# A change to a kernel

A Trainium2 kernel in raw Bass. Each change is traced through the code before it is run; then its result is given, and at the end why.

## The inputs

The reference program's inputs, by name, type and shape:

~~~text
L0_attn_x: float32 [4, 1024, 128]
L0_attn_Wq: float32 [128, 128]
L0_attn_Wk: float32 [128, 128]
L0_attn_Wv: float32 [128, 128]
L0_attn_Wo: float32 [128, 128]
L0_attn_bo: float32 [128]
L0_attn_rel_emb: float32 [17]
L0_ffn_W_in: float32 [128, 128]
L0_ffn_b_in: float32 [128]
L0_ffn_W_gate: float32 [128, 8]
L0_ffn_b_gate: float32 [8]
L0_ffn_W1: float32 [8, 128, 512]
L0_ffn_b1: float32 [8, 512]
L0_ffn_W2: float32 [8, 512, 128]
L0_ffn_b2: float32 [8, 128]
L0_ffn_W_out: float32 [128, 128]
L0_ffn_b_out: float32 [128]
~~~

## The kernel

This version passes the check below. Parts that the changes do not touch are left out, as marked.

~~~python
from contextlib import ExitStack
import concourse.bass as bass
from concourse import mybir
F32 = mybir.dt.float32
BF16 = mybir.dt.bfloat16
ALU = mybir.AluOpType
ACT = mybir.ActivationFunctionType
AXX = mybir.AxisListType.X
P = 128
BATCH = 4
SEQ = 1024
TOKENS = BATCH * SEQ
TILES = TOKENS // P
CHUNK = 512
CHUNKS = TOKENS // CHUNK
TPC = CHUNK // P
EXPERTS = 8
HID = 512
HT = HID // P
HEADS = 16
HD = 8
CLIP = 16
GROUPS = HEADS // 4
QT = SEQ // P
BAND = P + CLIP
LN_EPS = 1e-5
MASKED = -1e30
LOWEST = -3e38
SCALE = float(HD) ** -0.5
C_ID, C_SHIFT, C_NEG, C_SEL, C_QLO, C_KLO, C_ONE = 0, 128, 448, 576, 704, 705, 706
C_ALL = 707
def consts():
# ... lines 33 to 42 left out
    c[:, C_ONE] = np.where((r == 24) | (r == 25), -1.0, 0.0)
    return c
def build(nc, x, Wq, Wk, Wv, Wo, bo, rel_emb, W_in, b_in, W_gate, b_gate, W1, b1, W2, b2,
          W_out, b_out, cst, out, phases=("f1", "at", "f2")):
    ctx = ExitStack()
    with ctx:
        def sb(name, shape, dt=F32):
            return ctx.enter_context(nc.sbuf_tensor(name, shape, dt))
        def sem(name):
            return ctx.enter_context(nc.semaphore(name))
        PS = ctx.enter_context(nc.psum_tensor("PS", [P, 8, CHUNK], F32))
        bank = [PS[:, i, :] for i in range(8)]
        X = sb("X", [P, TILES, P])
        C = sb("C", [P, C_ALL])
        ident = C[:, C_ID:C_ID + P]
        ident_bf = sb("ident_bf", [P, P], BF16)
        neg_bf = sb("neg_bf", [P, P], BF16)
        w1_hi, w1_lo = (sb(n, [P, EXPERTS, HID], BF16) for n in ("w1_hi", "w1_lo"))
# ... lines 61 to 77 left out
        def carve():
            at = [0]
            def take(shape, dt=F32, parts=P):
                n = 1
                for s in shape:
                    n *= s
                words = n if dt == F32 else (n + 1) // 2
                v = big[0:parts, at[0]:at[0] + words]
                at[0] += words
                assert at[0] <= 33000, at[0]
                if dt != F32:
                    v = v.bitcast(dt)
                names = " ".join(f"a{i}" for i in range(len(shape)))
                if len(shape) > 1:
                    v = v.rearrange(f"p ({names}) -> p {names}", **{f"a{i}": s for i, s in enumerate(shape)})
                return v
            return take
        take = carve()
        stage = take([4096])
# ... lines 97 to 109 left out
        A = take([BAND])
        D = take([CLIP])
# ... lines 112 to 115 left out
        QF, QB = take([2, SEQ], BF16), take([2, SEQ], BF16)
        Kfull = take([2, CHUNK], BF16)
        KM = take([2, 4, SEQ], BF16)
        T = take([QT, 4, BAND])
        TD = take([QT, 4, P])
        E = take([2, QT, 4, 32], parts=CLIP)
        mxp = take([QT, 4, 3])
        nmax, nmr = take([QT, 4]), take([QT, 4])
        M4 = take([QT, P], BF16)
        PT = take([2, 4, CHUNK])
        vaug = take([QT, HEADS, 32])
        cs = take([CHUNK])
        rexp = take([CHUNK])
# ... lines 129 to 148 left out
        def link(dve, ins):
            chain[0] += 1
            ins.then_inc(s_vc, 1)
            dve.wait_ge(s_vc, chain[0])
        def ffn_semaphores(n):
            return {s: sem(f"ffn{n}_{s}") for s in (
                "stats", "sd", "xn_ready", "tr_full", "xnT_ready", "h_full", "h32_ready", "lg_full", "lg_ready",
                "hi_ready", "lo_ready", "rt_d", "rt_e", "route_ready", "up_full", "mid32_ready", "hi_act", "hi_dve",
                "lo_done", "dn_full", "acc_chain", "rc_ready", "rT_full", "rT_ready", "fa_full", "fa_ready",
                "fb_full", "x_done", "fa_chain")}
        F = {1: ffn_semaphores(1), 2: ffn_semaphores(2)}
# ... lines 160 to 179 left out
        def dve_normalise(dve, xn_ready, tr_full):
            with dve.Fori(0, CHUNKS // 2) as c2:
                for u in range(2):
                    dve.wait_ge(tr_full, c2 * 2 + (u + 1))
                    for k in range(TPC):
                        t = bass.ds(c2 * (2 * TPC) + (u * TPC + k), 1)
                        ins = dve.tensor_scalar(xn[:, u, k, :], X[:, t, :].rearrange("p a d -> p (a d)"), mean[:, t], rstd[:, t],
                                                ALU.subtract, ALU.mult)
                    ins.then_inc(xn_ready, 1)
        def b_steps(i):
            far = max(P * i - CLIP, 0)
            if far + BAND <= CHUNK:
                return [(0, far, True)]
            cut = min(far, CHUNK)
            return [(0, cut, False), (cut, far, True)]
        FILLS = [(i, u, n) for i in range(QT) for n in range(len(b_steps(i))) for u in range(2)]
        B_COUNT = [sum(len(b_steps(m)) for m in range(i)) for i in range(QT)]
        B_PER = sum(len(b_steps(i)) for i in range(QT))
        C_UNITS = [(c, k) for c in range(SEQ // CHUNK) for k in range(TPC * (c + 1))]
        CU = len(C_UNITS)
        def c_events(per_unit):
            ev = []
            for n in range(CU):
                ev += [("S", n, 0), "b", ("S", n, 1)]
                if n:
                    ev.append(("PV", n - 1))
                if n == 4:
                    ev.append(("CS", 0))
                ev.append(("S", n, 2))
                if per_unit == 2 or n % 2:
                    ev.append("b")
                ev.append(("S", n, 3))
                ev += {5: [("N", 0)], 6: [("N2", 0)], 8: [("O", 0)]}.get(n, [])
            return ev
        def slot_plan(g, lead):
            a_own = [[("A", 0, 0)], [("A", 0, 1), ("AD", 0, 0)], [("A", 0, 2), ("AD", 0, 1)],
                     [("A", 0, 3), ("AD", 0, 2)], [("AD", 0, 3)]] if g == 0 else []
            a_next = [[("A", g + 1, 0)], [("A", g + 1, 1), ("AD", g + 1, 0)], [("A", g + 1, 2), ("AD", g + 1, 1)],
                      [("A", g + 1, 3), ("AD", g + 1, 2)], [("AD", g + 1, 3)]] if g < GROUPS - 1 else [[]] * 5
            ev = []
            if lead:
                if g == 0:
                    ev += [("M",)] + a_own[0] + [("M2",)]
                    c = c_events(2)
                    k = c.index(("S", 3, 0))
                    head, rest = [e for e in c[:k] if e != "b"], c[k:]
                    cuts = [c_ for c_ in (0, 4, 8, 12)]
                    for m in range(4):
                        ev += head[cuts[m]:cuts[m] + 4 if m < 3 else len(head)] + a_own[m + 1]
                    ev += rest
                else:
                    ev += [("M",), "b", "b", ("M2",)] + c_events(1)
                ev += [("PV", CU - 1), ("CS", 1)] + a_next[0] + ["b", ("N", 1), "b"] + a_next[1] + [("N2", 1), "b"] \
                    + a_next[2] + [("O", 1), "b"] + a_next[3] + ["b"] + a_next[4]
            else:
                for p in a_own:
                    ev += p
                for k in range(len(FILLS)):
                    ev.append("b")
                    if k >= len(FILLS) - 5:
                        ev += a_next[k - len(FILLS) + 5]
            fills, out_ = list(FILLS), []
            for e in ev:
                if e != "b":
                    out_.append(e)
                elif fills:
                    out_.append(("B",) + fills.pop(0))
            out_ += [("B",) + f_ for f_ in fills]
            if g == 0:
                out_ += [("V", 0), ("V", 1)]
            return out_
        TAIL = [("M",), ("M2",)] + [e for e in c_events(1) if e != "b"] \
            + [("PV", CU - 1), ("CS", 1), ("N", 1), ("N2", 1), ("O", 1)]
        def run_plan(eng, handler):
            def batch(b, first):
                for g in range(GROUPS):
                    lead = not (first and g == 0)
                    pb, pg = (b, g - 1) if g else (b - 1, GROUPS - 1)
                    for ev in slot_plan(g, lead):
                        handler(eng, ev, b, g, pb, pg, first and g == 0, first and g <= 1)
            batch(0, True)
            with eng.Fori(1, BATCH) as b:
                batch(b, False)
            for ev in TAIL:
                handler(eng, ev, BATCH, 0, BATCH - 1, GROUPS - 1, False, False)
        def attention_handlers():
            a = {s_: sem("attn_" + s_) for s_ in (
                "stats", "sd", "xn_ready", "tr_full", "xT_ready", "hi_ready", "lo_ready", "w_loaded", "w_rep", "w_hi",
                "w_lo", "zeroed", "band_chain", "band_ready", "bo_added", "pr_full", "pr_ready", "split_done",
                "part_ready", "k_ready", "v_full", "v_ready", "t_ready", "mx_done", "m_chain", "m4_ready",
                "nm_ready", "mt_full", "mt_done", "td_ready", "s_full", "exp_done", "pv_done", "cs_ready", "den_full",
                "rec_ready", "rexp_ready", "rb_full", "ctxn_ready", "o_full", "x_added", "pool_steps")}
            a["b_full"] = [sem(f"attn_b_full{u}") for u in range(2)]
            a["b_free"] = [sem(f"attn_b_free{u}") for u in range(2)]
            def at_group(pb, pg, per, k):
                return pb * (GROUPS * per) + (pg * per + k)
            def pe_h(pe, ev, b, g, pb, pg, fresh, young):
                kind = ev[0]
                par, ppar = g % 2, pg % 2
                if kind == "A":
                    ag, p = ev[1], ev[2]
                    w_h, w_l = (wq_hi, wq_lo) if p < 2 else (wk_hi, wk_lo)
                    cols = bass.ds(b * SEQ + CHUNK * (p % 2), CHUNK)
                    misc_wait(pe)
                    pe.matmul(bank[7], w_h[:, ag, :], t_hi[:, cols], start=True, stop=False)
                    pe.matmul(bank[7], w_h[:, ag, :], t_lo[:, cols], start=False, stop=False)
                    pe.matmul(bank[7], w_l[:, ag, :], t_hi[:, cols], start=False, stop=True).then_inc(a["pr_full"], 1)
                    misc_used(a["pr_ready"], at_group(b, ag, 4, p + 1))
                elif kind == "V":
                    r = ev[1]
                    misc_wait(pe)
                    for k in range(TPC):
                        tok = bass.ds(b * SEQ + P * (TPC * r + k), P)
                        o = bank[7][:, P * k:P * (k + 1)]
                        pe.matmul(o, t_hi[:, tok], wv_hi, start=(k == 0), stop=False, skip_group_check=True)
                        pe.matmul(o, t_hi[:, tok], wv_lo, start=False, stop=False, skip_group_check=True)
                        ins = pe.matmul(o, t_lo[:, tok], wv_hi, start=False, stop=True, skip_group_check=True)
                    ins.then_inc(a["v_full"], 1)
                    misc_used(a["v_ready"], b * 2 + (r + 1))
                elif kind == "B":
                    i, u, n = ev[1:]
                    if i == 0 and u == 0:
                        pe.wait_ge(a["k_ready"], at_group(b, g, 2, 2))
                        pe.wait_ge(a["split_done"], at_group(b, g, 4, 2))
                    k0, k1, band = b_steps(i)[n]
                    cnt = B_COUNT[i] + n
                    if not (fresh and cnt == 0):
                        pe.wait_ge(a["b_free"][u], at_group(b, g, B_PER, cnt))
                    far = k1 - k0
                    w = BAND if i else P
                    for j in (2 * u, 2 * u + 1):
                        bk = bank[j]
                        qs = slice(P * i, P * (i + 1))
                        if band:
                            pe.matmul(bk[:, far + w - P:far + w], ident_bf[:], neg_bf[:],
                                      start=True, stop=False, skip_group_check=True)
                        if far:
                            ins = pe.matmul(bk[:, 0:far], QF[:, par, qs], KM[:, par, j, k0:k1],
                                            start=not band, stop=True, skip_group_check=True)
                        if band:
                            ins = pe.matmul(bk[:, far:far + w], QB[:, par, qs], KM[:, par, j, k1:k1 + w],
                                            start=False, stop=True, skip_group_check=True)
                    ins.then_inc(a["b_full"][u], 1)
                elif kind in ("M", "M2"):
                    r = 0 if kind == "M" else 1
                    pe.wait_ge(a["m4_ready"], at_group(pb, pg, 1, 1))
                    misc_wait(pe)
                    for k in range(TPC):
                        ins = pe.matmul(bank[7][:, P * k:P * (k + 1)], M4[:, TPC * r + k, :], ident_bf[:],
                                        start=(k == 0), stop=True, skip_group_check=True)
                    ins.then_inc(a["mt_full"], 1)
                    misc_used(a["mt_done"], at_group(pb, pg, 2, r + 1))
                elif kind == "S":
                    n, j = ev[1:]
                    c, kt = C_UNITS[n]
                    off = max(CHUNK * c, P * kt) - CHUNK * c
                    diag = P * kt >= CHUNK * c
                    if kt == 0 and j == 0:
                        pe.wait_ge(a["mt_done"], at_group(pb, pg, 2, c + 1))
                    if diag and j == 0:
                        pe.wait_ge(a["td_ready"], at_group(pb, pg, QT, kt + 1))
                    idx = 4 * n + j
                    bk = bank[4 + idx % 2]
                    if not (young and idx < 2 and pg == 0):
                        pe.wait_ge(a["exp_done"], at_group(pb, pg, 4 * CU, idx - 1))
                    far = off
                    if diag:
                        ins = pe.matmul(bk[:, off:off + P], TD[:, kt, j, :], ident, start=True, stop=True,
                                        is_transpose=True, skip_group_check=True)
                        far = off + P
                    if far < CHUNK:
                        ins = pe.matmul(bk[:, far:], KM[:, ppar, j, P * kt:P * (kt + 1)],
                                        QF[:, ppar, CHUNK * c + far:CHUNK * (c + 1)], start=not diag, stop=True,
                                        skip_group_check=True)
                    nq = P * (kt + 1) - CHUNK * c
                    if 0 <= nq < CHUNK:
                        ins = pe.matmul(bk[96:128, nq:nq + CLIP], E[:, ppar, kt + 1, j, :], ident[0:CLIP, 0:CLIP],
                                        start=False, stop=True, skip_group_check=True)
                    ins.then_inc(a["s_full"], 1)
                elif kind == "PV":
                    n = ev[1]
                    c, kt = C_UNITS[n]
                    off = max(CHUNK * c, P * kt) - CHUNK * c
                    pe.wait_ge(a["exp_done"], at_group(pb, pg, 4 * CU, 4 * n + 4))
                    if n == 0:
                        pe.wait_ge(a["v_ready"], pb * 2 + 2)
                    if kt == 0 and not (young and c == 0 and pg == 0):
                        pe.wait_ge(a["cs_ready"], at_group(pb, pg, 2, c))
                    last = kt == TPC * (c + 1) - 1
                    for j in range(4):
                        ins = pe.matmul(bank[6][32 * j:32 * (j + 1), off:], vaug[:, kt, 4 * pg + j, :],
                                        PT[:, n % 2, j, off:], start=(kt == 0), stop=last,
                                        skip_group_check=True)
                    ins.then_inc(a["pv_done"], 1)
                elif kind == "N":
                    c = ev[1]
                    pe.wait_ge(a["cs_ready"], at_group(pb, pg, 2, c + 1))
                    misc_wait(pe)
                    for k in range(TPC):
                        ins = pe.matmul(bank[7][:, 4 * k:4 * k + 4], cs[:, P * k:P * (k + 1)], sum_rows,
                                        start=(k == 0), stop=True, skip_group_check=True)
                    ins.then_inc(a["den_full"], 1)
                    misc_used(a["rec_ready"], at_group(pb, pg, 2, c + 1))
                elif kind == "N2":
                    c = ev[1]
                    pe.wait_ge(a["rexp_ready"], at_group(pb, pg, 2, c + 1))
                    misc_wait(pe)
                    for k in range(TPC):
                        ins = pe.matmul(bank[7][:, P * k:P * (k + 1)], rexp[:, P * k:P * (k + 1)], ident,
                                        start=(k == 0), stop=True, is_transpose=True, skip_group_check=True)
                    ins.then_inc(a["rb_full"], 1)
                    misc_used(a["ctxn_ready"], at_group(pb, pg, 2, c + 1))
                elif kind == "O":
                    c = ev[1]
                    pe.wait_ge(a["ctxn_ready"], at_group(pb, pg, 2, c + 1))
                    misc_wait(pe)
                    for k in range(TPC):
                        ins = pe.matmul(bank[7][:, P * k:P * (k + 1)], ctxn[:, c, P * k:P * (k + 1)], wo_rep[:, pg, :],
                                        start=(k == 0), stop=True, skip_group_check=True)
                    ins.then_inc(a["o_full"], 1)
                    misc_used(a["x_added"], at_group(pb, pg, 2, c + 1))
            misc = [None]
            def misc_wait(pe):
                if misc[0] is not None:
                    pe.wait_ge(*misc[0])
            def misc_used(sem_, value):
                misc[0] = (sem_, value)
            def act_h(act, ev, b, g, pb, pg, fresh, young):
                kind = ev[0]
                if kind == "A":
                    ag, p = ev[1], ev[2]
                    s = p % 2
                    act.wait_ge(a["pr_full"], at_group(b, ag, 4, p + 1))
                    if not (fresh and ag == 0 and p < 2):
                        act.wait_ge(a["split_done"], at_group(b, ag, 4, p - 1))
                    if p < 2:
                        act.activation(pr_band[:, s, :], bank[7], ACT.Identity, scale=SCALE)
                        act.activation(pr_far[:, s, :], bank[7], ACT.Identity, scale=sq_far).then_inc(a["pr_ready"], 1)
                    else:
                        act.activation(pr_far[:, s, :], bank[7], ACT.Identity).then_inc(a["pr_ready"], 1)
                elif kind == "V":
                    r = ev[1]
                    act.wait_ge(a["v_full"], b * 2 + (r + 1))
                    act.activation(vaug[:, TPC * r:TPC * (r + 1), :, 0:HD].rearrange("p t h d -> p (t h) d"),
                                   bank[7].rearrange("p (th d) -> p th d", d=HD),
                                   ACT.Identity).then_inc(a["v_ready"], 1)
                elif kind == "CS":
                    c = ev[1]
                    act.wait_ge(a["pv_done"], at_group(pb, pg, CU, 4 if c == 0 else CU))
                    if not (young and c == 0 and pg == 0):
                        act.wait_ge(a["ctxn_ready"], at_group(pb, pg, 2, c))
                    act.activation(cs, bank[6], ACT.Identity).then_inc(a["cs_ready"], 1)
                elif kind == "N2":
                    c = ev[1]
                    act.wait_ge(a["rec_ready"], at_group(pb, pg, 2, c + 1))
                    if not (young and c == 0 and pg == 0):
                        act.wait_ge(a["rb_full"], at_group(pb, pg, 2, c))
                    act.activation(rexp.rearrange("p (k r) -> p k r", r=32),
                                   rec.unsqueeze(2).to_broadcast([P, 4 * TPC, 32]),
                                   ACT.Identity).then_inc(a["rexp_ready"], 1)
                elif kind == "S":
                    n, j = ev[1:]
                    c, kt = C_UNITS[n]
                    off = max(CHUNK * c, P * kt) - CHUNK * c
                    if j == 0 and not (young and n < 2 and pg == 0):
                        act.wait_ge(a["pv_done"], at_group(pb, pg, CU, n - 1))
                    idx = 4 * n + j
                    act.wait_ge(a["s_full"], at_group(pb, pg, 4 * CU, idx + 1))
                    act.activation(PT[:, n % 2, j, off:], bank[4 + idx % 2][:, off:],
                                   ACT.Exp).then_inc(a["exp_done"], 1)
            def pool_h(pool, ev, b, g, pb, pg, fresh, young):
                kind = ev[0]
                if kind == "A":
                    ag, p = ev[1], ev[2]
                    pool.wait_ge(a["pr_ready"], at_group(b, ag, 4, p + 1))
                    if not (fresh and ag == 0 and p < 2):
                        pool.wait_ge(a["split_done"], at_group(b, ag, 4, p - 1))
                    pool.sem_inc(a["pool_steps"], 1)
                    s = p % 2
                    if p < 2:
# ... lines 460 to 463 left out
                        pool.wait_ge(a["part_ready"], at_group(b, ag, 4, p + 1))
                        cols, apar = slice(CHUNK * s, CHUNK * (s + 1)), ag % 2
                        pool.tensor_tensor(QF[:, apar, cols], pr_far[:, s, :], part_far[:, s, :], ALU.subtract)
                        pool.tensor_tensor(QB[:, apar, cols], pr_band[:, s, :], part_band[:, s, :],
                                           ALU.subtract).then_inc(a["split_done"], 1)
                    else:
                        pool.tensor_scalar(part_far[:, s, :], pr_far[:, s, :], C[:, C_KLO:C_KLO + 1],
                                           C[:, C_ONE:C_ONE + 1], ALU.mult, ALU.add).then_inc(a["part_ready"], 1)
                        pool.wait_ge(a["part_ready"], at_group(b, ag, 4, p + 1))
                        if not (fresh and ag == 0):
                            pool.wait_ge(a["k_ready"], at_group(b, ag, 2, p - 3))
                        pool.tensor_tensor(Kfull[:, s, :], pr_far[:, s, :], part_far[:, s, :],
                                           ALU.subtract).then_inc(a["split_done"], 1)
                elif kind == "M":
                    pool.wait_ge(a["nm_ready"], at_group(pb, pg, 1, 1))
                    if not (young and pg == 0):
                        pool.wait_ge(a["s_full"], at_group(pb, pg, 4 * CU, 0))
                    for i in range(QT):
                        pool.tensor_tensor(TD[:, i, :, :], T[:, i, :, CLIP:],
                                           nmr[:, i, :].unsqueeze(2).to_broadcast([P, 4, P]),
                                           ALU.add).then_inc(a["td_ready"], 1)
            def band_max(dve, b, g, i):
                lo = 0 if i else CLIP
                for u in range(2):
                    dve.wait_ge(a["b_free"][u], at_group(b, g, B_PER, B_COUNT[i] + len(b_steps(i))))
                dve.tensor_reduce(mxp[:, i, :, 2], T[:, i, :, lo:], AXX, ALU.max).then_inc(a["mx_done"], 1)
            def dve_h(dve, ev, b, g, pb, pg, fresh, young):
                kind = ev[0]
                par, ppar = g % 2, pg % 2
                if kind == "AD":
                    ag, p = ev[1], ev[2]
                    s, apar = p % 2, ag % 2
                    cols = slice(CHUNK * s, CHUNK * (s + 1))
                    if p >= 2:
                        dve.wait_ge(a["split_done"], at_group(b, ag, 4, p + 1))
                        for j in range(4):
                            rows = slice(32 * j, 32 * (j + 1))
                            ins = dve.tensor_copy(KM[rows, apar, j, cols], Kfull[rows, s, :])
                        ins.then_inc(a["k_ready"], 1)
                elif kind == "B":
                    i, u, n = ev[1:]
                    pair = PS[:, 2 * u:2 * u + 2, :]
                    js = slice(2 * u, 2 * u + 2)
                    k0, k1, band = b_steps(i)[n]
                    cnt = B_COUNT[i] + n
                    far = k1 - k0
                    dve.wait_ge(a["b_full"][u], at_group(b, g, B_PER, cnt + 1))
                    if not band:
                        dve.tensor_reduce(mxp[:, i, js, 0], pair[:, :, 0:far], AXX,
                                          ALU.max).then_inc(a["b_free"][u], 1)
                        return
                    lo = 0 if i else CLIP
                    w = BAND - lo
                    if not fresh and u == 0:
                        dve.wait_ge(a["td_ready"], at_group(b, g, QT, i + 1 - QT))
                    if i:
                        dve.tensor_tensor(E[:, par, i, js, CLIP:], pair[0:CLIP, :, far:far + CLIP],
                                          D[0:CLIP, :].unsqueeze(1).to_broadcast([CLIP, 2, CLIP]), ALU.mult)
                    if far:
                        dve.tensor_reduce(mxp[:, i, js, 1], pair[:, :, 0:far], AXX, ALU.max)
                    dve.tensor_tensor(T[:, i, js, lo:], pair[:, :, far:far + w],
                                      A[:, lo:].unsqueeze(1).to_broadcast([P, 2, w]),
                                      ALU.mult).then_inc(a["b_free"][u], 1)
                    if u == 1 and i:
                        band_max(dve, b, g, i - 1)
                    if u == 1 and i == QT - 1:
                        dve.wait_ge(a["b_free"][u], at_group(b, g, B_PER, cnt + 1))
                        band_max(dve, b, g, i)
                elif kind == "M":
                    k = [0]
                    dve.wait_ge(a["mx_done"], at_group(pb, pg, QT, QT))
                    m4v = M4.rearrange("p t (j r) -> p t j r", r=32)
                    def step(ins):
                        k[0] += 1
                        ins.then_inc(a["m_chain"], 1)
                        dve.wait_ge(a["m_chain"], at_group(pb, pg, 3, k[0]))
                    step(dve.tensor_reduce(nmax, mxp, AXX, ALU.max, negate=True))
                    step(dve.tensor_copy(m4v[:, :, :, 24], nmax))
                    step(dve.tensor_tensor(m4v[:, :, :, 25], nmax, m4v[:, :, :, 24], ALU.subtract))
                    dve.sem_inc(a["m4_ready"], 1)
                    dve.tensor_tensor(nmr, m4v[:, :, :, 24], m4v[:, :, :, 25], ALU.add).then_inc(a["nm_ready"], 1)
                elif kind == "M2":
                    for r in range(2):
                        cols = slice(CHUNK * r, CHUNK * (r + 1))
                        dve.wait_ge(a["mt_full"], at_group(pb, pg, 2, r + 1))
                        dve.tensor_tensor(QF[:, ppar, cols], bank[7], QF[:, ppar, cols],
                                          ALU.add).then_inc(a["mt_done"], 1)
                elif kind == "N":
                    c = ev[1]
                    dve.wait_ge(a["den_full"], at_group(pb, pg, 2, c + 1))
                    if not (young and c == 0 and pg == 0):
                        dve.wait_ge(a["rexp_ready"], at_group(pb, pg, 2, c))
                    dve.reciprocal(rec, bank[7][:, 0:4 * TPC]).then_inc(a["rec_ready"], 1)
                elif kind == "N2":
                    c = ev[1]
                    dve.wait_ge(a["rb_full"], at_group(pb, pg, 2, c + 1))
                    dve.tensor_tensor(ctxn[:, c, :], bank[7], cs, ALU.mult).then_inc(a["ctxn_ready"], 1)
                elif kind == "O":
                    c = ev[1]
                    dve.wait_ge(a["o_full"], at_group(pb, pg, 2, c + 1))
                    if not (young and c == 0 and pg == 0):
                        dve.wait_ge(a["x_added"], at_group(pb, pg, 2, c))
                    tiles = bass.ds(pb * QT + TPC * c, TPC)
                    dve.tensor_tensor(X[:, tiles, :], bank[7].rearrange("p (t d) -> p t d", t=TPC), X[:, tiles, :],
                                      ALU.add).then_inc(a["x_added"], 1)
            return a, pe_h, act_h, pool_h, dve_h
        a, pe_h, act_h, pool_h, dve_h = attention_handlers() if "at" in phases else (None,) * 5
        def sp_attention(sp):
            if "f1" in phases:
                sp.wait_ge(F[1]["x_done"], CHUNKS)
            else:
                sp.wait_ge(s_lo, 2)
            for i, w in enumerate((Wq, Wk, Wv)):
                sp.dma_start(wqkv[:, i, :], w).then_inc(a["w_loaded"], 16)
            sp.wait_ge(a["zeroed"], 1)
            for j in range(4):
                sp.dma_start(wo_rep[32 * j:32 * j + HD, :, :],
                             Wo.rearrange("(g j d) n -> j d g n", j=4, d=HD)[j]).then_inc(a["w_loaded"], 16)
        def pool_attention(pool):
            if "f1" in phases:
                pool.wait_ge(F[1]["x_done"], CHUNKS)
            else:
                pool.wait_ge(s_lo, 2)
            pool.memset(wo_rep, 0.0).then_inc(a["zeroed"], 1)
            pool.memset(wq_rep, 0.0)
            pool.memset(wk_rep, 0.0)
            pool.memset(M4, 0.0)
            pool.memset(E, 0.0)
            pool.memset(KM, 0.0)
# ... lines 593 to 603 left out
            with pool.Fori(0, CHUNKS // 2) as c2:
                for u in range(2):
                    pool.wait_ge(a["hi_ready"], c2 * 2 + (u + 1))
                    cols = bass.ds(c2 * (2 * CHUNK) + u * CHUNK, CHUNK)
                    pool.tensor_tensor(t_lo[:, cols], xT32[:, u, :], t_hi[:, cols],
                                       ALU.subtract).then_inc(a["lo_ready"], 1)
            pool.wait_ge(a["band_ready"], 1)
# ... lines 611 to 631 left out
        def pe_attention(pe):
            pe.sem_inc(a["tr_full"], 2)
            with pe.Fori(0, CHUNKS // 2) as c2:
                for u in range(2):
                    c1 = c2 * 2 + (u + 1)
                    pe.wait_ge(a["xT_ready"], c1)
                    pe_transpose_chunk(pe, u, a["xn_ready"], a["tr_full"], c1)
            pe.wait_ge(a["lo_ready"], CHUNKS + 2)
            pe.wait_ge(a["hi_ready"], CHUNKS)
            pe.wait_ge(a["w_lo"], 1)
            pe.wait_ge(a["xT_ready"], CHUNKS + 2)
            run_plan(pe, pe_h)
# ... lines 644 to 677 left out
        def _(sp):
            sp.dma_start(C[:], cst).then_inc(s_w, 16)
            for b in range(BATCH):
                sp.dma_start(X[:, QT * b:QT * (b + 1), :],
                             x[b].rearrange("(t p) d -> p t d", p=P)).then_inc(s_x, 16)
            sp.dma_start(w_in[:], W_in).then_inc(s_w, 16)
# ... lines 684 to 697 left out
            if "at" in phases:
                sp_attention(sp)
            last = F[2] if "f2" in phases else None
            for c in range(CHUNKS):
                if last:
                    sp.wait_ge(last["x_done"], c + 1)
                else:
                    sp.wait_ge(s_in_done, 1)
                b, r = c // 2, c % 2
# ... lines 707 to 709 left out
        N_W = 16 * 11
        def dve_ffn(dve, f, n):
# ... lines 712 to 738 left out
            with dve.Fori(0, CHUNKS) as c:
# ... lines 740 to 743 left out
                for e in range(EXPERTS + 1):
                    if e < EXPERTS:
                        s = e % 2
                        dve.wait_ge(f["dn_full"], c * EXPERTS + (e + 1))
                        for ht in range(HT):
                            dve.wait_ge(f["mid32_ready"], c * 32 + (HT * e + ht + 1 + HT))
                            if ht % 2:
                                dve.tensor_copy(mid_hi[:, s, ht, :], mid32[:, ht, :]).then_inc(f["hi_dve"], 1)
                                dve.wait_ge(f["hi_dve"], c * 16 + (2 * e + ht // 2 + 1))
                            else:
                                dve.wait_ge(f["hi_act"], c * 16 + (2 * e + ht // 2 + 1))
                            dve.tensor_tensor(mid_lo[:, s, ht, :], mid32[:, ht, :], mid_hi[:, s, ht, :],
                                              ALU.subtract).then_inc(f["lo_done"], 1)
                    if e > 0:
# ... lines 758 to 761 left out
                        for k in range(TPC):
                            if e == 1:
                                ins = dve.tensor_scalar(acc[:, k, :], y[:, k, :], route_c[:, k, e - 1:e], None,
                                                        ALU.mult)
                            else:
                                ins = dve.scalar_tensor_tensor(out=acc[:, k, :], in0=y[:, k, :],
                                                               scalar=route_c[:, k, e - 1:e], in1=acc[:, k, :],
# ... lines 769 to 819 left out
        def pe_transpose_chunk(pe, u, xn_ready, tr_full, c1):
            pe.wait_ge(xn_ready, c1)
            for k in range(TPC):
                ins = pe.matmul(bank[u][:, P * k:P * (k + 1)], xn[:, u, k, :], ident, start=(k == 0), stop=True,
                                is_transpose=True, skip_group_check=True)
            ins.then_inc(tr_full, 1)
        def pe_ffn(pe, f, n):
            pe.sem_inc(f["h_full"], 2)
            pe.sem_inc(f["tr_full"], 2)
            with pe.Fori(0, CHUNKS // 2) as c2:
                for u in range(2):
# ... lines 831 to 835 left out
                    for k in range(TPC):
                        ins = pe.matmul(bank[4 + u][:, EXPERTS * k:EXPERTS * (k + 1)], h32[:, u, P * k:P * (k + 1)],
                                        w_gate[:], start=(k == 0), stop=True, skip_group_check=True)
                    ins.then_inc(f["lg_full"], 1)
            if n == 1:
# ... lines 841 to 848 left out
            with pe.Fori(0, CHUNKS) as c:
                cols = bass.ds(c * CHUNK, CHUNK)
                pe.wait_ge(f["rc_ready"], c + 1)
                for k in range(TPC):
                    ins = pe.matmul(bank[7][0:EXPERTS, P * k:P * (k + 1)], route_c[:, k, :], ident,
                                    start=(k == 0), stop=True, is_transpose=True, skip_group_check=True)
                ins.then_inc(f["rT_full"], 1)
                for e in range(EXPERTS + 1):
                    if e < EXPERTS:
                        for ht in range(HT):
                            i = HT * e + ht
                            pe.wait_ge(f["mid32_ready"], c * 32 + (i + 1))
                            w_h, w_l = w1_hi[:, e, P * ht:P * (ht + 1)], w1_lo[:, e, P * ht:P * (ht + 1)]
                            pe.matmul(bank[ht], w_h, t_hi[:, cols], start=True, stop=False)
                            pe.matmul(bank[ht], w_h, t_lo[:, cols], start=False, stop=False)
                            pe.matmul(bank[ht], w_l, t_hi[:, cols], start=False,
                                      stop=True).then_inc(f["up_full"], 1)
                    if e > 0:
# ... lines 867 to 870 left out
                        for k in range(TPC):
                            tok = slice(P * k, P * (k + 1))
                            for ht in range(HT):
                                m_h, m_l = mid_hi[:, s, ht, tok], mid_lo[:, s, ht, tok]
                                o = bank[4 + s][:, tok]
                                pe.matmul(o, m_h, w2_hi[:, d, ht, :], start=(k == 0 and ht == 0), stop=False,
                                          skip_group_check=True)
                                pe.matmul(o, m_h, w2_lo[:, d, ht, :], start=False, stop=False,
                                          skip_group_check=True)
                                ins = pe.matmul(o, m_l, w2_hi[:, d, ht, :], start=False, stop=(ht == HT - 1),
                                                skip_group_check=True)
                        ins.then_inc(f["dn_full"], 1)
                pe.wait_ge(f["rT_ready"], c + 1)
                pe.matmul(bank[6], b2_rows[:], routeT, start=True, stop=False, skip_group_check=True)
                pe.wait_ge(f["acc_chain"], c * EXPERTS + (EXPERTS + 2))
                for k in range(TPC):
# ... lines 887 to 895 left out
        def pool_ffn(pool, f):
            pool.sem_inc(f["lo_ready"], 2)
            with pool.Fori(0, CHUNKS // 2) as c2:
                for u in range(2):
                    pool.wait_ge(f["hi_ready"], c2 * 2 + (u + 1))
                    cols = bass.ds(c2 * (2 * CHUNK) + u * CHUNK, CHUNK)
                    pool.tensor_tensor(t_lo[:, cols], h32[:, u, :], t_hi[:, cols],
                                       ALU.subtract).then_inc(f["lo_ready"], 1)
        @block.gpsimd
        def _(pool):
            for e in range(EXPERTS):
                ins = pool.memset(order[:, e:e + 1], float(EXPERTS - e))
            ins.then_inc(s_cst, 1)
            if "f1" in phases:
                pool_ffn(pool, F[1])
            if "at" in phases:
                pool_attention(pool)
            if "f2" in phases:
                pool_ffn(pool, F[2])
# ... lines 915 to 938 left out
        def _(act):
            act.wait_ge(s_stage, 16)
            act.activation(w1_hi[:].rearrange("p e h -> p (e h)"), stage, ACT.Identity).then_inc(s_hi, 1)
            act.wait_ge(s_stage, 32)
            act.activation(w2_hi[:].rearrange("p e t d -> p (e t d)"), stage, ACT.Identity).then_inc(s_hi, 1)
            act.wait_ge(s_w, N_W)
            if "f1" in phases:
                act_ffn(act, F[1], 1)
            if "at" in phases:
                act_attention(act)
            if "f2" in phases:
                act_ffn(act, F[2], 2)
        @block.tensor
        def _(pe):
            pe.wait_ge(s_w, N_W)
            pe.transpose(bank[6][:, 0:EXPERTS * HT], b1_rows[:], C[0:EXPERTS * HT, C_ID:C_ID + EXPERTS * HT]).then_inc(s_b1T, 1)
            if "f1" in phases:
                pe_ffn(pe, F[1], 1)
            if "at" in phases:
                pe_attention(pe)
            if "f2" in phases:
                pe_ffn(pe, F[2], 2)
_INS = ["L0_attn_x", "L0_attn_Wq", "L0_attn_Wk", "L0_attn_Wv", "L0_attn_Wo", "L0_attn_bo", "L0_attn_rel_emb",
        "L0_ffn_W_in", "L0_ffn_b_in", "L0_ffn_W_gate", "L0_ffn_b_gate", "L0_ffn_W1", "L0_ffn_b1", "L0_ffn_W2",
        "L0_ffn_b2", "L0_ffn_W_out", "L0_ffn_b_out"]
def kernel(**inputs):
# ... lines 965 to 970 left out
    for name in _INS:
        a = _np.ascontiguousarray(inputs[name])
        arrays[f"in_{name}"] = a
        args.append(nc.dram_tensor(f"in_{name}", a.shape, _mybir.dt.from_np(a.dtype), kind="ExternalInput").ap())
    c = consts()
    arrays["consts"] = c
    args.append(nc.dram_tensor("consts", c.shape, _mybir.dt.float32, kind="ExternalInput").ap())
    args.append(nc.dram_tensor("out_0", (BATCH, SEQ, P), _mybir.dt.float32, kind="ExternalOutput").ap())
# ... lines 979 to 982 left out
~~~

## The check

Each version is built for the chip and then run in the instruction-level simulator with its race detector on. The run must end, and the outputs must be finite and agree with the reference within bounds. A version can fail by a data race, a semaphore race, a deadlock, NaN or inf, wrong values, a read of memory that it has not written, or a refusal by the build. The simulator fills memory that was never written with NaN and refuses most reads of bytes that still belong to an earlier tile. The race detector takes semaphore waits and drains, with what follows from them, as order. Queue order serves between TensorE's matmuls and transposes, except in the row-tile case below; on another engine it does not order a compute instruction's write after an earlier compute instruction's read, whatever the distance. It also counts as data races, when nothing orders them, two engines on one PSUM bank and 32-partition quadrant, reads included; two matmuls from different row tiles of one tiling mode into one bank and quadrant; and two Pool instructions in which different Q7 cores both read or both write the same 16 partitions, the cores being counted from each operand's start partition. A wait on an engine's compute instruction covers its earlier compute instructions. Most reads of SBUF or PSUM bytes last written under another tensor's name are refused, padding included.

## Change 1, to the kernel above

~~~diff
--- before.py
+++ after.py
@@ -192,9 +192,11 @@
                 return [(0, far, True)]
             cut = min(far, CHUNK)
             return [(0, cut, False), (cut, far, True)]
-        FILLS = [(i, u, n) for i in range(QT) for n in range(len(b_steps(i))) for u in range(2)]
-        B_COUNT = [sum(len(b_steps(m)) for m in range(i)) for i in range(QT)]
-        B_PER = sum(len(b_steps(i)) for i in range(QT))
+        FILL_ORDER = [(7, 0), (6, 0), (0, 0), (5, 0), (1, 0), (4, 0), (2, 0), (3, 0), (4, 1), (5, 1), (6, 1), (7, 1)]
+        FILLS = [(i, u, n) for i, n in FILL_ORDER for u in range(2)]
+        B_PER = len(FILL_ORDER)
+        def fill_at(i, n):
+            return FILL_ORDER.index((i, n))
         C_UNITS = [(c, k) for c in range(SEQ // CHUNK) for k in range(TPC * (c + 1))]
         CU = len(C_UNITS)
         def c_events(per_unit):
@@ -209,7 +211,7 @@
                 if per_unit == 2 or n % 2:
                     ev.append("b")
                 ev.append(("S", n, 3))
-                ev += {5: [("N", 0)], 6: [("N2", 0)], 8: [("O", 0)]}.get(n, [])
+                ev += {5: [("N", 0)], 6: [("ND", 0), ("N2", 0)], 7: [("N2D", 0), ("O", 0)], 8: [("OD", 0)]}.get(n, [])
             return ev
         def slot_plan(g, lead):
             a_own = [[("A", 0, 0)], [("A", 0, 1), ("AD", 0, 0)], [("A", 0, 2), ("AD", 0, 1)],
@@ -219,7 +221,7 @@
             ev = []
             if lead:
                 if g == 0:
-                    ev += [("M",)] + a_own[0] + [("M2",)]
+                    ev += [("M",), ("M2",)] + a_own[0]
                     c = c_events(2)
                     k = c.index(("S", 3, 0))
                     head, rest = [e for e in c[:k] if e != "b"], c[k:]
@@ -228,12 +230,15 @@
                         ev += head[cuts[m]:cuts[m] + 4 if m < 3 else len(head)] + a_own[m + 1]
                     ev += rest
                 else:
-                    ev += [("M",), "b", "b", ("M2",)] + c_events(1)
-                ev += [("PV", CU - 1), ("CS", 1)] + a_next[0] + ["b", ("N", 1), "b"] + a_next[1] + [("N2", 1), "b"] \
-                    + a_next[2] + [("O", 1), "b"] + a_next[3] + ["b"] + a_next[4]
+                    ev += [("M",), ("M2",), "b"] + c_events(1)
+                v = [("V", 0), ("V", 1)] if g == 0 else []
+                ev += ["b", ("PV", CU - 1), ("CS", 1)] + v[:1] + a_next[0] + ["b", ("N", 1), "b", ("ND", 1)] + v[1:] \
+                    + ["b"] + a_next[1] + [("N2", 1), "b", ("N2D", 1)] + a_next[2] + [("O", 1), "b", ("OD", 1)] \
+                    + a_next[3] + ["b"] + a_next[4]
             else:
                 for p in a_own:
                     ev += p
+                ev += [("V", 0), ("V", 1)]
                 for k in range(len(FILLS)):
                     ev.append("b")
                     if k >= len(FILLS) - 5:
@@ -245,11 +250,9 @@
                 elif fills:
                     out_.append(("B",) + fills.pop(0))
             out_ += [("B",) + f_ for f_ in fills]
-            if g == 0:
-                out_ += [("V", 0), ("V", 1)]
             return out_
         TAIL = [("M",), ("M2",)] + [e for e in c_events(1) if e != "b"] \
-            + [("PV", CU - 1), ("CS", 1), ("N", 1), ("N2", 1), ("O", 1)]
+            + [("PV", CU - 1), ("CS", 1), ("N", 1), ("ND", 1), ("N2", 1), ("N2D", 1), ("O", 1), ("OD", 1)]
         def run_plan(eng, handler):
             def batch(b, first):
                 for g in range(GROUPS):
@@ -298,11 +301,11 @@
                     misc_used(a["v_ready"], b * 2 + (r + 1))
                 elif kind == "B":
                     i, u, n = ev[1:]
-                    if i == 0 and u == 0:
+                    if (i, u, n) == FILLS[0]:
                         pe.wait_ge(a["k_ready"], at_group(b, g, 2, 2))
                         pe.wait_ge(a["split_done"], at_group(b, g, 4, 2))
                     k0, k1, band = b_steps(i)[n]
-                    cnt = B_COUNT[i] + n
+                    cnt = fill_at(i, n)
                     if not (fresh and cnt == 0):
                         pe.wait_ge(a["b_free"][u], at_group(b, g, B_PER, cnt))
                     far = k1 - k0
@@ -320,15 +323,17 @@
                             ins = pe.matmul(bk[:, far:far + w], QB[:, par, qs], KM[:, par, j, k1:k1 + w],
                                             start=False, stop=True, skip_group_check=True)
                     ins.then_inc(a["b_full"][u], 1)
-                elif kind in ("M", "M2"):
-                    r = 0 if kind == "M" else 1
+                elif kind == "M":
                     pe.wait_ge(a["m4_ready"], at_group(pb, pg, 1, 1))
                     misc_wait(pe)
-                    for k in range(TPC):
-                        ins = pe.matmul(bank[7][:, P * k:P * (k + 1)], M4[:, TPC * r + k, :], ident_bf[:],
-                                        start=(k == 0), stop=True, skip_group_check=True)
-                    ins.then_inc(a["mt_full"], 1)
-                    misc_used(a["mt_done"], at_group(pb, pg, 2, r + 1))
+                    if not (young and pg == 0):
+                        pe.wait_ge(a["cs_ready"], at_group(pb, pg, 2, 0))
+                    for r in range(2):
+                        for k in range(TPC):
+                            ins = pe.matmul(bank[7 - r][:, P * k:P * (k + 1)], M4[:, TPC * r + k, :], ident_bf[:],
+                                            start=(k == 0), stop=True, skip_group_check=True)
+                        ins.then_inc(a["mt_full"], 1)
+                    misc_used(a["mt_done"], at_group(pb, pg, 2, 1))
                 elif kind == "S":
                     n, j = ev[1:]
                     c, kt = C_UNITS[n]
@@ -363,6 +368,7 @@
                     pe.wait_ge(a["exp_done"], at_group(pb, pg, 4 * CU, 4 * n + 4))
                     if n == 0:
                         pe.wait_ge(a["v_ready"], pb * 2 + 2)
+                        pe.wait_ge(a["mt_done"], at_group(pb, pg, 2, 2))
                     if kt == 0 and not (young and c == 0 and pg == 0):
                         pe.wait_ge(a["cs_ready"], at_group(pb, pg, 2, c))
                     last = kt == TPC * (c + 1) - 1
@@ -485,7 +491,7 @@
             def band_max(dve, b, g, i):
                 lo = 0 if i else CLIP
                 for u in range(2):
-                    dve.wait_ge(a["b_free"][u], at_group(b, g, B_PER, B_COUNT[i] + len(b_steps(i))))
+                    dve.wait_ge(a["b_free"][u], at_group(b, g, B_PER, fill_at(i, len(b_steps(i)) - 1) + 1))
                 dve.tensor_reduce(mxp[:, i, :, 2], T[:, i, :, lo:], AXX, ALU.max).then_inc(a["mx_done"], 1)
             def dve_h(dve, ev, b, g, pb, pg, fresh, young):
                 kind = ev[0]
@@ -505,7 +511,7 @@
                     pair = PS[:, 2 * u:2 * u + 2, :]
                     js = slice(2 * u, 2 * u + 2)
                     k0, k1, band = b_steps(i)[n]
-                    cnt = B_COUNT[i] + n
+                    cnt = fill_at(i, n)
                     far = k1 - k0
                     dve.wait_ge(a["b_full"][u], at_group(b, g, B_PER, cnt + 1))
                     if not band:
@@ -546,19 +552,19 @@
                     for r in range(2):
                         cols = slice(CHUNK * r, CHUNK * (r + 1))
                         dve.wait_ge(a["mt_full"], at_group(pb, pg, 2, r + 1))
-                        dve.tensor_tensor(QF[:, ppar, cols], bank[7], QF[:, ppar, cols],
+                        dve.tensor_tensor(QF[:, ppar, cols], bank[7 - r], QF[:, ppar, cols],
                                           ALU.add).then_inc(a["mt_done"], 1)
-                elif kind == "N":
+                elif kind == "ND":
                     c = ev[1]
                     dve.wait_ge(a["den_full"], at_group(pb, pg, 2, c + 1))
                     if not (young and c == 0 and pg == 0):
                         dve.wait_ge(a["rexp_ready"], at_group(pb, pg, 2, c))
                     dve.reciprocal(rec, bank[7][:, 0:4 * TPC]).then_inc(a["rec_ready"], 1)
-                elif kind == "N2":
+                elif kind == "N2D":
                     c = ev[1]
                     dve.wait_ge(a["rb_full"], at_group(pb, pg, 2, c + 1))
                     dve.tensor_tensor(ctxn[:, c, :], bank[7], cs, ALU.mult).then_inc(a["ctxn_ready"], 1)
-                elif kind == "O":
+                elif kind == "OD":
                     c = ev[1]
                     dve.wait_ge(a["o_full"], at_group(pb, pg, 2, c + 1))
                     if not (young and c == 0 and pg == 0):
~~~

### Trace

1. The diff, in order.
 - `FILL_ORDER`, `B_PER` and `fill_at` replace `B_COUNT`: fills of banks 0-3, `b_full`/`b_free` counts.
 - `c_events`: new events "ND", "N2D", "OD"; `("O", 0)` moves to n = 7.
 - `slot_plan`: "M2" follows "M" at once; V moves from the slot's end to the middle (bank 7, `vaug`); the "b" places change.
 - `TAIL`: the new events.
 - `pe_h` B: first-fill test and `cnt`.
 - `pe_h` M: both halves at once, banks 7 and 6, new wait on `cs_ready`; M2 becomes empty on PE.
 - `pe_h` PV: new wait on `mt_done`.
 - `band_max`, `dve_h` B: `fill_at`.
 - `dve_h` M2 reads `bank[7 - r]`; N, N2, O become ND, N2D, OD.

2. Fill list. `b_steps`: i = 0..3 give one band step (i = 3: far 368, 368 + 144 = 512). i = 4 gives (0,496,False),(496,496,True); i = 5..7 give two steps. That is 4 + 8 = 12 pairs, and `FILL_ORDER` names exactly these, so `B_PER` = 12 as before. FILLS has 24 entries, u = 0 then 1.

3. Fill counts. The first fill is (7,0,0), equal to `FILLS[0]`. It reads `KM[:, par, j, 0:512]` and QF columns 896:1024. Its waits are `k_ready` at 2 per group (AD p = 2 and 3, both halves) and `split_done` 2 (both Q halves). PE waits `b_free[u]` ≥ 12·group + cnt, and cnt is the position in the list, so each u is reused only after DVE's release. DVE waits cnt + 1. Trip 0: 0 and 1; (4,0): 5 and 6; (7,1): 11 and 12.

4. Does `band_max(dve, b, g, i - 1)` still run after band i - 1? Band steps stand at positions 2, 4, 6, 7, 8, 9, 10, 11 for i = 0..7, in rising order. At band 1, u = 1, `band_max(0)` waits for 3 on both semaphores, already incremented by DVE's position-2 instructions. At i = 7, `band_max(6)` waits 11, then 12, then `band_max(7)`. No self-deadlock. The early non-band fills write `mxp[:, i, js, 0]`; the previous group's reader is the `nmax` reduce in M, which is followed by a wait on `m_chain`, and M precedes every fill of the slot. The same-engine overwrite is therefore ordered. `mx_done` at 8 comes after every fill, so the next M sees all maxima.

5. T and E. A band with u = 0 waits `td_ready` at i + 1 of the previous group before overwriting T; Pool emits TD in rising i, and the bands rise too. E is doubled by `par`; S reads `ppar`, and fills of a slot follow, through `b_full`, the S matmuls two groups back.

6. Are all 24 fills emitted? Lead, g > 0: 1 + 18 + 7 = 26 places. Lead, g = 0: 24 - 6 + 7 = 25. The non-lead slot has 24. Surplus "b" is dropped by `elif fills`. For g = 0 the first "b" lies in `rest`, after `a_own[4]`, so `k_ready` can be met.

7. M on bank 6. Earlier users of bank 6 are PV (PE) and CS (ACT read). M waits `cs_ready` at 2·(previous groups), so both CS reads of every earlier group are done. It is skipped only for the first batch's g = 1, where the value would be 0. There the FFN reads by DVE and ACT come before `m4_ready` (DVE) and the `pr_ready` held by `misc_wait` (ACT). The 512-column half fits one bank; k = 0 clears the written-bits and the later blocks overwrite.

8. Release of bank 6. PV n = 0 waits `mt_done` at 2, DVE's second add, which read `bank[6]`. Later PV follow on PE, and CS follows `pv_done`. Bank 7 is released by `misc_used(a["mt_done"], ... 1)`, the r = 0 add, which is the one reading `bank[7]`. S c = 0 waits 1 and c = 1 waits 2, matching QF's halves. M4 is rewritten only after DVE's `mt_full` waits of both halves.

9. At the loop start, `misc` holds the constant of batch 0 (`x_added` 6). Does M at b = 2 overtake OD? M also waits `m4_ready`, incremented on DVE after M's chain waits, behind the OD of slot g = 3. A wait on a DVE compute instruction covers its earlier compute instructions, and M's chain waits are such waits, so the bank 7 read is finished. The analogous stale value in TAIL closes through `m4_ready` too.

10. Separated DVE halves, c = 0. PE N follows S(5,3); `misc` is `rec_ready`. Unit 6 has only S, PV and B, none on bank 7. ND, then N2: ACT waits `rec_ready`, PE waits `rexp_ready`. N2D precedes O, O waits `ctxn_ready`, OD comes after unit 8. No bank 7 user falls between. The B fills that DVE meets before ND were issued by PE before N2, so no cycle arises. CS 1 waits `ctxn_ready` 1, which N2D of unit 7 supplies, before `cs` is overwritten.

11. End of slot. PE: V0 (waits `x_added` of OD 0), A0 (`v_ready`), B, N1 (`pr_ready`), B, V1 (`rec_ready`), B, A1, N2, B, A2 (`ctxn_ready`), O1, B, A3 (`x_added`). DVE runs ND before it needs anything behind V1, N2D before AD 1, OD before AD 2. ACT: CS1, V0, A0, V1, A1, N2, A2, A3; each waits on a PE item issued before PE's own matching stall. Pool has only M and A. No cycle shows.

12. V moved: is `vaug` overwritten while batch b - 1's group 3 still reads it? V0 stands after PV(CU - 1) on PE, and ACT writes after `v_full`. The Trainium skill's TensorE page says matmuls complete in program order, so all PV reads are over. Consumers wait `v_ready` pb·2 + 2.

13. First slot: V now precedes the fills, so `k_ready` no longer stands before it. ACT A p = 3 has waited `split_done` 2, hence Pool is past its preamble and past its `band_ready` wait. The line that initialises `vaug` is among the left-out lines of pool_attention or dve_attention; if Pool does it, the order holds. It is not guessed further.

14. A(g+1) writes QF and KM of `ppar`: PE's A follows every S of the slot, and the chain `pr_full`, `pr_ready`, `split_done` carries that order to Pool and DVE. M2's write precedes S through `mt_done`.

15. Weighing. No printed line leaves an access unordered or a wait unmet. The riskiest new access is M's write of bank 6 against CS and its read against PV; the `cs_ready` wait and `pe.wait_ge(a["mt_done"], at_group(pb, pg, 2, 2))` close it. The residual doubt is the hidden `vaug` initialisation. The forecast is a pass.

Verdict before the run: it passes the check (chance of passing: 86 in 100).

### Result

The version passed the check.

## Why change 1 passed

A near version deadlocked:

~~~text
DeadlockException: Deadlock detected!
simulate(): machine quiescent with 26 timeline(s) still parked — deadlock:
  core 0 I-1667: parked on SemWait { wait: SyncWait { sync_type: semaphore, id: 212, ant_name: Some("attn_b_full1"), wait_mode: sem_ge_imm, wait_value: Some(23), wait_reg: None }, receive_overhead_ns: 7 }
  core 0 I-268: parked on SemWait { wait: SyncWait { sync_type: semaphore, id: 185, ant_name: Some("attn_pr_ready"), wait_mode: sem_ge_imm, wait_value: Some(10), wait_reg: None }, receive_overhead_ns: 8 }
[cut]
~~~

From that version to this one:

~~~diff
--- before.py
+++ after.py
@@ -233,7 +233,7 @@
                     ev += [("M",), ("M2",), "b"] + c_events(1)
                 v = [("V", 0), ("V", 1)] if g == 0 else []
-                ev += ["b", ("PV", CU - 1), ("CS", 1)] + v[:1] + a_next[0] + ["b", ("N", 1)] + v[1:] + a_next[1] \
-                    + ["b", ("ND", 1), ("N2", 1)] + a_next[2] + ["b", ("N2D", 1), ("O", 1)] + a_next[3] \
-                    + ["b", ("OD", 1)] + a_next[4]
+                ev += ["b", ("PV", CU - 1), ("CS", 1)] + v[:1] + a_next[0] + ["b", ("N", 1), "b", ("ND", 1)] + v[1:] \
+                    + ["b"] + a_next[1] + [("N2", 1), "b", ("N2D", 1)] + a_next[2] + [("O", 1), "b", ("OD", 1)] \
+                    + a_next[3] + ["b"] + a_next[4]
             else:
                 for p in a_own:
~~~

The easiest place to break is the end of a lead slot, where the DVE half of `("N", 1)` is now a separate event. PE's N fills bank 7, and `misc_used(a["rec_ready"], ...)` makes the next bank-7 matmul wait for DVE's `reciprocal` in `("ND", 1)`. Fills use banks 0-3 and do not call `misc_wait`. What keeps it right is `("N", 1), "b", ("ND", 1)] + v[1:]`: DVE meets only one fill between the N and ND events, and PE issues that fill before any event that waits `rec_ready`.

The near version had `("N", 1)] + v[1:] + a_next[1] + ["b", ("ND", 1), ...`. In slot g = 1, PE's `("A", 2, 1)` waits `rec_ready`. The fill behind it is the 22nd "b" (1 + 18 + 3), so `FILLS[21]` = (6, 1, 1) with cnt 10, and DVE waits `attn_b_full1` ≥ 12 + 11 = 23, as printed, before it can reach ND. The `attn_pr_ready` ≥ 10 (8 + 2) wait is likely Pool's, for that same A. PE's own wait is in the cut part.

The rule comes from the code: each engine runs its event list in order, and no wait may need an event placed later behind itself. Before the change, DVE handled "N" itself, ahead of the next "b" and A.

The trace in hindsight. The forecast was right. Step 11 decided it: "DVE runs ND before it needs anything behind V1" is the property the near version loses. In slot g = 1 there is no V, and A1 takes V1's place as the event that waits `rec_ready`. Step 15 named a different access as riskiest; the near run points to the slot order. Step 13 rested on left-out lines about who initialises `vaug`; the clean run settles that doubt for the checker, and it also settles the stale constant of step 9. Nothing was run on a chip.

To carry over. When one event is split into a producer half and a consumer half in a shared per-engine plan, check that no event between them makes the consumer engine wait for work that the producer engine issues only after waiting for that consumer.
